# A change to a kernel

A Trainium2 kernel in raw Bass. Each change is traced through the code before it is run; then its result is given, and at the end why.

## The inputs

From the reference program:

~~~python
kernel_name = 'mk_recurrent_d1_jaxref_r2_4894c2'
_drawn_inputs = setup_inputs
def setup_inputs(seed: int=0):
    np.random.seed(seed)
    _w = jnp.asarray
    def _L0_attn_setup():
        import jax, jax.numpy as jnp
        import numpy as np
        LN_EPS = 1e-05
        key = jax.random.key(seed)
        ks = jax.random.split(key, 5)
        B, S, E, H = (4, 512, 512, 16)
        sd = E ** (-0.5)
        return {'x': jax.random.normal(ks[0], (B, S, E), jnp.float32), 'Wq': jax.random.normal(ks[1], (E, E), jnp.float32) * sd, 'Wk': jax.random.normal(ks[2], (E, E), jnp.float32) * sd, 'Wv': jax.random.normal(ks[3], (E, E), jnp.float32) * sd, 'bias_table': jax.random.normal(ks[4], (2 * S - 1, H), jnp.float32) * 0.02, 'ln_gamma': jnp.ones((E,), jnp.float32), 'ln_beta': jnp.zeros((E,), jnp.float32)}
    _L0_attn_in = _L0_attn_setup()
    def _L0_ffn_setup():
        import jax, jax.numpy as jnp
        import numpy as np
        import math
        BETA = 0.9
        THRESHOLD = 1.0
        NUM_STEPS = 5
        ALPHA = 2.0
        @jax.custom_vjp
        def spike_fn(u):
            return (u > 0).astype(u.dtype)
        def _spike_fwd(u):
            return (spike_fn(u), u)
        def _spike_bwd(u, g):
            s = jnp.pi / 2.0 * ALPHA * u
            return (g * (ALPHA / 2.0) / (1.0 + s * s),)
        spike_fn.defvjp(_spike_fwd, _spike_bwd)
        key = jax.random.key(seed)
        k1, k2, k3 = jax.random.split(key, 3)
        n_embd = 512
        x = jax.random.normal(k1, (4, 1024, n_embd), dtype=jnp.float32)
        W_fc = jax.random.normal(k2, (4 * n_embd, n_embd), dtype=jnp.float32) / math.sqrt(n_embd)
        W_proj = jax.random.normal(k3, (n_embd, 4 * n_embd), dtype=jnp.float32) / math.sqrt(4 * n_embd)
        return {'x': x, 'W_fc': W_fc, 'W_proj': W_proj}
    _L0_ffn_in = _L0_ffn_setup()
    _d = {'L0_attn_x': _L0_attn_in['x'], 'L0_attn_Wq': _L0_attn_in['Wq'], 'L0_attn_Wk': _L0_attn_in['Wk'], 'L0_attn_Wv': _L0_attn_in['Wv'], 'L0_attn_bias_table': _L0_attn_in['bias_table'], 'L0_attn_ln_gamma': _L0_attn_in['ln_gamma'], 'L0_attn_ln_beta': _L0_attn_in['ln_beta'], 'L0_ffn_W_fc': _L0_ffn_in['W_fc'], 'L0_ffn_W_proj': _L0_ffn_in['W_proj']}
    _x0 = _d['L0_attn_x']
    _d['L0_attn_x'] = jax.random.normal(jax.random.fold_in(jax.random.key(seed), 1), (8, 1024, 512), dtype=_x0.dtype)
    del _x0
    return _d
def setup_inputs(seed=0):
    import zlib
    import numpy as np
    out = dict(_drawn_inputs(seed))
    spreads = {'L0_attn_ln_gamma': (1.0, 0.2), 'L0_attn_ln_beta': (0.0, 0.1)}
    factors = {'L0_attn_Wq': 6.036, 'L0_attn_Wk': 5.863}
    for name, (base, spread) in spreads.items():
        noise = np.random.default_rng([zlib.crc32(name.encode()), seed]).standard_normal(out[name].shape)
        drawn = base * np.exp(spread * noise) if base else spread * noise
        out[name] = jnp.asarray(drawn.astype(out[name].dtype))
    for name, factor in factors.items():
        out[name] = (out[name] * factor).astype(out[name].dtype)
    return out
~~~

## The kernel

This version passes the check below. Parts that the changes do not touch are left out, as marked.

~~~python
import math
from contextlib import ExitStack
import numpy as np
import concourse.bass as bass
from concourse import mybir
ALU = mybir.AluOpType
ACT = mybir.ActivationFunctionType
F32 = mybir.dt.float32
F16 = mybir.dt.float16
BF16 = mybir.dt.bfloat16
I32 = mybir.dt.int32
AX = mybir.AxisListType.X
P = 128
BANK = 512
LN_EPS = 1e-5
STEPS = 5
BETA = 0.9
EXPONENT = 0x7F800000
EXP_LN_SET = 6
EB = 4
FB = 16
TERMS = ((0, 0), (0, 1), (1, 0))
def spike_thresholds():
    f = np.float32
    def spikes(y):
        mem, count = f(0.0), 0
        for _ in range(STEPS):
            mem = f(f(f(f(BETA) * mem) + y) - f(1.0 if mem > f(1.0) else 0.0))
            count += int(mem > f(1.0))
        return count
    found = []
    for n in range(1, STEPS + 1):
        low, high = f(0.0), f(2.0)
        while np.nextafter(low, high) < high:
            middle = f((low + high) / f(2.0))
            low, high = (low, middle) if spikes(middle) >= n else (middle, high)
        found.append(float(high))
    return found
def gate_steps():
    gates = [n / STEPS / (1.0 + math.exp(-n / STEPS)) for n in range(STEPS + 1)]
    return [b - a for a, b in zip(gates, gates[1:])]
def load_exp_ln_tables(nc, act):
    act.add_instruction(mybir.InstLoadActFuncSet(
        name=nc.get_next_instruction_name(), engine=mybir.EngineType.Activation,
        ins=[], outs=[], act_func_set_id=EXP_LN_SET))
def wait(eng, s, value):
    if not (isinstance(value, int) and value <= 0):
        eng.wait_ge(s, value)
class SpikingGate:
    def __init__(self, nc, ctx, d):
        self.nc, self.d = nc, d
        sem = lambda name: ctx.enter_context(nc.semaphore(name))
        sb = lambda name, shape: ctx.enter_context(nc.sbuf_tensor(name, shape, F32))
        self.recurrence_or_probs = sb("recurrence_or_probs", [P, 4, 4, 512])
        self.gate_or_tokens = sb("gate_or_tokens", [P, 12, 512])
        self.x_or_gate = sb("x_or_gate", [P, 4, 512])
        self.gamma_beta = sb("gamma_beta", [P, 2, 512])
        self.gamma, self.beta = self.gamma_beta[:, 0, :], self.gamma_beta[:, 1, :]
        self.y, self.spikes = self.recurrence_or_probs[:, 1], self.recurrence_or_probs[:, 2]
        self.product = self.spikes
        self.thresholds = spike_thresholds()
        self.further = gate_steps()
        self.gate = self.gate_or_tokens[:, 0:4]
        self.last_y = self.gate
        self.base = self.x_or_gate
        self.xT_first = self.gate_or_tokens[:, 4:12].rearrange("p a n -> p (a n)").bitcast(F16).rearrange(
            "p (a k s) -> p a k s", a=2, k=EB)
        self.y_ready = sem("y_ready")
        self.counted = sem("counted")
        self.gated = sem("gated")
        self.sig_done = sem("sig_done")
        self.norm_loaded = sem("norm_loaded")
        self.base_loaded = sem("base_loaded")
        self.multiplied = sem("multiplied")
        self.last_counted = sem("last_counted")
        self.gate_stored = sem("gate_stored")
    def load_base(self, eng, c):
        wait(eng, self.gate_stored, c * 32)
        eng.dma_start(self.base[:], self.d["x"].rearrange("(c t p) e -> c p t e", p=P, t=4)[c]).then_inc(self.base_loaded, 16)
    def multiply(self, c, t):
        pool, gate, product, done = self.nc.gpsimd, self.gate[:, t, :], self.product[:, t, :], (c * 4 + t) * 3
        if t == 0:
            pool.wait_ge(self.norm_loaded, 32)
            pool.wait_ge(self.base_loaded, c * 16 + 16)
        pool.wait_ge(self.gated, c * 4 + t + 1)
        self.nc.gpsimd.tensor_tensor(product, gate, self.beta, ALU.mult).then_inc(self.multiplied, 1)
        pool.wait_ge(self.multiplied, done + 1)
        self.nc.gpsimd.tensor_tensor(self.base[:, t, :], self.base[:, t, :], product, ALU.add).then_inc(self.multiplied, 1)
        pool.wait_ge(self.multiplied, done + 2)
        self.nc.gpsimd.tensor_tensor(gate, gate, self.gamma, ALU.mult).then_inc(self.multiplied, 1)
        pool.wait_ge(self.multiplied, done + 3)
    def last_step(self, n, gate):
        pool, NC = self.nc.gpsimd, self.d["x"].shape[0] // 512
        if n < 36:
            t, i, adds = n // 9, (n % 9 + 1) // 2, n % 9 and n % 9 % 2 == 0
            spare = self.last_y[:, 0, :] if t == 3 else gate[:, t + 1, :]
            if n == 0:
                pool.wait_ge(self.y_ready, NC * 4)
            if adds:
                self.nc.gpsimd.tensor_tensor(gate[:, t, :], gate[:, t, :], spare, ALU.add).then_inc(self.last_counted, 1)
            else:
                self.nc.gpsimd.tensor_scalar(spare if i else gate[:, t, :], self.last_y[:, t, :], self.thresholds[i],
                                             self.further[i], ALU.is_ge, ALU.mult).then_inc(self.last_counted, 1)
            pool.wait_ge(self.last_counted, n + 1)
        else:
            t, m = (n - 36) // 3, (n - 36) % 3
            if n == 36:
                pool.wait_ge(self.base_loaded, NC * 16)
            if m == 0:
                op = self.nc.gpsimd.tensor_tensor(self.last_y[:, t, :], gate[:, t, :], self.beta, ALU.mult)
            elif m == 1:
                op = self.nc.gpsimd.tensor_tensor(self.base[:, t, :], self.base[:, t, :], self.last_y[:, t, :], ALU.add)
            else:
                op = self.nc.gpsimd.tensor_tensor(gate[:, t, :], gate[:, t, :], self.gamma, ALU.mult)
            op.then_inc(self.multiplied, 1)
            pool.wait_ge(self.multiplied, (NC - 1) * 12 + n - 35)
    def store(self, eng, c, gate=None):
        eng.wait_ge(self.multiplied, c * 12 + 12)
        for name, tiles in (("gate", self.gate if gate is None else gate), ("base", self.base[:])):
            eng.dma_start(self.d[name].rearrange("(c t p) e -> c p t e", p=P, t=4)[c], tiles).then_inc(self.gate_stored, 16)
    def count_spikes(self, c, t, i):
        dve, y, spikes = self.nc.vector, self.y[:, t, :], self.spikes[:, t, :]
        if i == 0:
            dve.wait_ge(self.y_ready, c * 4 + t + 1)
            wait(dve, self.multiplied, c * 12)
            op = self.nc.vector.tensor_scalar(spikes, y, self.thresholds[0], None, ALU.is_ge)
        else:
            dve.wait_ge(self.counted, c * 20 + t * STEPS + i)
            op = self.nc.vector.scalar_tensor_tensor(spikes, y, self.thresholds[i], spikes, ALU.is_ge, ALU.add)
        op.then_inc(self.counted, 1)
    def gate_tile(self, c, t):
        dve, gate = self.nc.vector, self.gate[:, t, :]
        dve.wait_ge(self.sig_done, c * 12 + t * 3 + 3)
        self.nc.vector.scalar_tensor_tensor(gate, self.spikes[:, t, :], 1.0 / STEPS, gate,
                                            ALU.mult, ALU.mult).then_inc(self.gated, 1)
    def sigmoid(self, c, t, i):
        act, gate = self.nc.scalar, self.gate[:, t, :]
        if i == 0:
            act.wait_ge(self.counted, c * 20 + t * STEPS + STEPS)
            if t == 0:
                wait(act, self.gate_stored, c * 32)
            op = self.nc.scalar.activation(gate, self.spikes[:, t, :], ACT.Exp, scale=-1.0 / STEPS)
        else:
            act.wait_ge(self.sig_done, c * 12 + t * 3 + i)
            if i == 1:
                op = self.nc.scalar.activation(gate, gate, ACT.Ln, bias=1.0)
            else:
                op = self.nc.scalar.activation(gate, gate, ACT.Exp, scale=-1.0)
        op.then_inc(self.sig_done, 1)
HEADS = 16
HD = 32
HG = 4
S = 1024
TB = S // P
SLOT_STEPS = 16
SCALE = 512.0 ** -0.5
TW = S
TABLE_COLS = S - 1 + P
ROWS = 3 * HD
TILE_LAG = 3
WEIGH_LAG = 3
TURN_AT = {c * 8 + 5 + (c == 0) + h: (c + 1, 2 * h) for c in range(15) for h in range(2)}
FIRST_TILES = 2 * (SLOT_STEPS - TILE_LAG)
FIRST_QK_MID = {14 * 8 + 6: 1}
FIRST_QK_END = {14 * 8 + 5: 0, 14 * 8 + 6: 2, 14 * 8 + 7: 3}
SQUARE_AT = {14: (0, 0), 15: (1, 0), 16: (2, 0)}
QKV_AT = {22: 0, 23: 1, 30: 2}
QKV_LO_AT = {23: 0, 30: 1, 31: 2}
TURNS_AT = ({4: (0, 1), 5: (2, 3)}, {3: (0, 1), 4: (2, 3)})
TURNS_LO_AT = ({5: (0, 1), 6: (2, 3)}, {4: (0, 1), 5: (2, 3)})
GATES_AT = ({4: (0,), 5: (1,), 6: (2,)}, {4: (0,), 6: (1, 2)})
class FirstGroup:
    def __init__(self, nc, ctx):
        self.nc = nc
        sem = lambda name: ctx.enter_context(nc.semaphore(name))
        shared = ctx.enter_context(nc.sbuf_tensor("x_or_queries", [P, 3, 4, 512], F32))
        half = lambda i: shared[:, i].rearrange("p a n -> p (a n)").bitcast(F16)
        self.x_in, self.xn = shared[:, 0], shared[:, 1]
        self.xn_part = half(2).rearrange("p (a t n) -> p a t n", a=2, t=4)
        self.turns = shared[:, 0].rearrange("p a n -> p (a n)").rearrange("p (j t n) -> p j t n", j=4, t=2)
        self.turn_part = half(1).rearrange("p (a j t n) -> p a j t n", a=2, j=4, t=2)
        self.nat = half(0).rearrange("p (w a s) -> p w a s", w=2, a=2)
        self.qst = half(1).rearrange("p (j s) -> p j s", j=HG)
        self.kst = half(2).rearrange("p (j s) -> p j s", j=HG)
        self.ones_set = sem("first_ones_set")
        self.qk_ps = sem("qk_ps")
        self.qk_hi = sem("qk_hi")
        self.qk_read = sem("qk_read")
        self.stacked = [sem(f"stacked{j}") for j in range(HG)]
        self.nmax = ctx.enter_context(nc.sbuf_tensor("nmax", [P, 2, HG, TB], F32))
        self.den = ctx.enter_context(nc.sbuf_tensor("den", [P, 2, HG, TB], F32))
        self.lnd = ctx.enter_context(nc.sbuf_tensor("lnd", [P, 2, HG, 4], F32))
        self.sub = ctx.enter_context(nc.sbuf_tensor("sub", [P, 3, HG, 4], F32))
        self.unit = ctx.enter_context(nc.sbuf_tensor("unit", [P, HG, 4], F32))
        self.subT = ctx.enter_context(nc.sbuf_tensor("subT", [P, 2, 4, HG, HD], F16))
        self.sub_rows = ctx.enter_context(nc.sbuf_tensor("sub_rows", [P, 2, 512], F16))
        self.sub_set = sem("sub_set")
        self.ln_done = sem("ln_done")
        self.sub_step = sem("sub_step")
        self.rows_ps = sem("rows_ps")
        self.rows_read = sem("rows_read")
        self.rows_loaded = [sem(f"rows_loaded{i}") for i in range(2)]
        self.s_done = sem("s_done")
        self.max_done = sem("max_done")
        self.sum_done = sem("sum_done")
    def of_tile(self, i):
        return i % 16 // 4, i // 16 * 4 + i % 4
    def set_constants(self, pool):
        self.nc.gpsimd.memset(self.unit[:], 1.0).then_inc(self.sub_set, 1)
        self.nc.gpsimd.memset(self.subT[:], 0.0).then_inc(self.sub_set, 1)
        pool.wait_ge(self.sub_set, 2)
    def subtracted(self, pool, G, par, half):
        n, sub, step = G * 2 + half, self.sub, self.sub_step
        base = n * 6
        pool.wait_ge(self.ln_done, n + 1)
        wait(pool, self.rows_ps, n - 1)
        wait(pool, step, base)
        columns = lambda r: self.subT[:, half, :, :, r].rearrange("p q j -> p j q")
        self.nc.gpsimd.tensor_tensor(sub[:, 0], self.nmax[:, par, :, half * 4:half * 4 + 4], self.lnd[:, half],
                                     ALU.subtract).then_inc(step, 1)
        for r in range(2):
            pool.wait_ge(step, base + 2 * r + 1)
            self.nc.gpsimd.tensor_tensor(columns(r), sub[:, r], self.unit[:], ALU.mult).then_inc(step, 1)
            pool.wait_ge(step, base + 2 * r + 2)
            self.nc.gpsimd.tensor_tensor(sub[:, r + 1], sub[:, r], columns(r), ALU.subtract).then_inc(step, 1)
        pool.wait_ge(step, base + 5)
        self.nc.gpsimd.tensor_tensor(columns(2), sub[:, 2], self.unit[:], ALU.mult).then_inc(step, 1)
    def ln_sums(self, act, G, par, half):
        act.wait_ge(self.sum_done, G * 32 + half * 16 + 16)
        self.nc.scalar.activation(self.lnd[:, half], self.den[:, par, :, half * 4:half * 4 + 4], ACT.Ln).then_inc(self.ln_done, 1)
    def rows(self, pe, bank, identh, G, half):
        pe.wait_ge(self.sub_step, (G * 2 + half) * 6 + 6)
        for q in range(4):
            last = self.nc.tensor.matmul(bank[:, q * P:(q + 1) * P], self.subT[:, half, q].rearrange("p j r -> p (j r)"),
                                         identh[:], start=True, stop=True)
        last.then_inc(self.rows_ps, 1)
    def take_rows(self, dve, bank, G, half):
        dve.wait_ge(self.rows_ps, G * 2 + half + 1)
        wait(dve, self.rows_loaded[half], G * 64)
        self.nc.vector.tensor_copy(self.sub_rows[:, half, :], bank).then_inc(self.rows_read, 1)
    def load_rows(self, sp, qst, G, half):
        sp.wait_ge(self.rows_read, G * 2 + half + 1)
        for j in range(HG):
            sp.dma_start(qst[ROWS:ROWS + SUBTRACTED, j, half * 512:(half + 1) * 512],
                         self.sub_rows[j * HD:j * HD + SUBTRACTED, half, :]).then_inc(self.rows_loaded[half], 16)
    def stack(self, sp, nat, qst, kst):
        for j in range(HG):
            rows = slice(j * HD, (j + 1) * HD)
            for dst, at, src, part in ((qst, 0, 0, 0), (kst, 0, 1, 0), (qst, 1, 0, 0),
                                       (kst, 1, 1, 1), (qst, 2, 0, 1), (kst, 2, 1, 0)):
                sp.dma_start(dst[at * HD:(at + 1) * HD, j, :], nat[rows, src, part, :]).then_inc(self.stacked[j], 16)
PAIRS = FB // 2
HALF = 256
RINGW = 3
PRODUCTS = 7
FROM_A12, FROM_S2, FROM_S3, FROM_S1, FROM_S4, FROM_A22 = 1, 2, 3, 4, 5, 6
TURN_3, TURN_2, TURN_1, TURN_4 = 0, 1, 2, 3
def feed_forward(nc, d, w, spiking, first, NC):
    TURNED = 2 * 4 * EB * 16
    LAST = NC * PAIRS - 1
    with ExitStack() as ctx:
        sb = lambda name, shape, dt: ctx.enter_context(nc.sbuf_tensor(name, shape, dt))
        pt = lambda name, shape, dt: ctx.enter_context(nc.psum_tensor(name, shape, dt))
        sem = lambda name: ctx.enter_context(nc.semaphore(name))
        ident = w["ident"]
        y_ready = spiking.y_ready
        x_in, xn, xn_part = first.x_in, first.xn, first.xn_part
        turns = first.turns
        turn_part = first.turn_part
        xnT = sb("xnT_part", [P, 2, 2, EB, 512], F16)
        other = spiking.recurrence_or_probs[:, 0].rearrange("p a n -> p (a n)").bitcast(F16)
        xnS = [sb("xnS_part", [P, 2, 4, 2, HALF], F16),
               other.rearrange("p (a j k s) -> p a j k s", a=2, j=4, k=2)]
        stats = sb("stats", [P, 4, 6], F32)
        mv = sb("mv", [P, 4, 2], F32)
        rs = sb("rs", [P, 8, 4], F32)
        snap = sb("snap", [P, 3, HALF], F32)
        u = sb("u", [P, 2, 512], F32)
        hid = sb("hid", [P, 2, 512], F32)
        hid_part = sb("hid_part", [P, 4, 2, 512], F16)
        ones = sb("ones", [P, P], BF16)
        norms = sb("norms", [P, 12], F32)
        work = sb("work", [P, 24], F32)
        rows, known = d["tableT"].shape
        table = sb("table", [rows, d["table_ext"].shape[1]], F32)
        y = spiking.y
        ps_y = pt("ps_y", [P, 4, BANK], F32)
        ps_fc = pt("ps_fc", [P, 2, BANK], F32)
        ps_t = pt("ps_t", [P, 2, BANK], F32)
        s_first = xnT[:, NC % 2].rearrange("p a k n -> p (a k n)").bitcast(F32).rearrange("p (i s) -> p i s", i=2)
        first_bank = lambda k: (ps_t if k < 2 else ps_fc)[:, k % 2, :]
        sum_a, sum_b, sum_c = ps_fc[:, 0, :HALF], ps_fc[:, 1, :HALF], ps_fc[:, 1, HALF:]
        u11, u12, u21, u22 = u[:, 0, :HALF], u[:, 0, HALF:], u[:, 1, :HALF], u[:, 1, HALF:]
        loaded = [sem(f"loaded{n}") for n in range(11)]
        ones_set = sem("ones_set")
        ident_step = sem("ident_step")
        squared = sem("squared")
        summed = sem("summed")
        normed = [sem(f"normed{i}") for i in range(3)]
        rooted = [sem(f"rooted{i}") for i in range(3)]
        scale_step = [sem(f"scale_step{i}") for i in range(3)]
        inverted = sem("inverted")
        fc_largest = sem("fc_largest")
        fc_summed = sem("fc_summed")
        fc_hi = sem("fc_hi")
        fc_lo = sem("fc_lo")
        fc_stored = [sem(f"fc_stored{i}") for i in range(RINGW)]
        fc_loaded = [sem(f"fc_loaded{i}") for i in range(RINGW)]
        pr_hi = sem("pr_hi")
        pr_lo = sem("pr_lo")
# ... lines 311 to 353 left out
        def quarter(p, i, h):
            at = p % 2 * HALF + i * P
            return raw_fc[p // 2][:, 2 * h:2 * h + 2, at:at + P]
# ... lines 357 to 363 left out
        def made_into(p, m, part):
            if m == 0:
                return w["fc"][:, p % RINGW, 0:2, part]
            if m == 1:
                return w["fc"][:, p % RINGW, FROM_A22, part]
            return w["fc"][:, p % RINGW, 2 * m - 2:2 * m, part]
        SCALE_FC, SCALE_PR, SCALE_Q, SCALE_K, SCALE_V = 12, 13, 14, 15, 16
        FC, PROJ, QKV = 0, 1, 2
        STEPS_OF = (3, 4, 6)
        def square_of(n):
            if n < 4:
                return ring[:, n * 2048:(n + 1) * 2048]
            if n < 8:
                return flat(w["pr"][:, 1, 4 * (n - 4):4 * (n - 4) + 4, :]).bitcast(BF16)
            return flat(w["qkv"[n - 8]][:, 1]).bitcast(BF16)
        def made_in(s):
            return len(range(s, PAIRS, RINGW))
# ... lines 381 to 389 left out
            def load_x(c):
                if c == 1:
                    sp.wait_ge(xs_ps, 4)
                sp.dma_start(x_in[:], d["x"].rearrange("(c t p) e -> c p t e", p=P, t=4)[c]).then_inc(x_loaded, 16)
# ... lines 394 to 402 left out
            def load_qkv(m, name):
                sp.dma_start(raw_qkv[m], d[name].rearrange("(k p) n -> p k n", p=P)).then_inc(loaded[8 + m], 16)
# ... lines 405 to 518 left out
            def take_bank(i):
                if last_read[i]:
                    pe.wait_ge(*last_read[i])
# ... lines 522 to 655 left out
            def first_rows():
                pe.wait_ge(first.max_done, FIRST_TILES)
                first.rows(pe, ps_t[:, 0, :], w["identh"], 0, 0)
# ... lines 659 to 719 left out
            def square_piece(n):
                act.wait_ge(loaded[n], 16)
                nc.scalar.activation(square_of(n), flat(raw_fc[n] if n < 4 else raw_pr[n - 4]), ACT.Square).then_inc(squared, 1)
            def square_part(m, k):
                if k == 0:
                    act.wait_ge(loaded[8 + m], 16)
                nc.scalar.activation(square_of(8 + m)[:, k * BANK:(k + 1) * BANK], raw_qkv[m][:, k, :], ACT.Square).then_inc(squared, 1)
# ... lines 727 to 743 left out
            def store_quarters(p):
                act.wait_ge(fc_lo, p * 4 + 4)
                nc.scalar.dma_start(d["fc_made"][p], w["fc"][:, p % RINGW].rearrange("p i a k n -> p (i a k n)")).then_inc(fc_stored[p % RINGW], 16)
# ... lines 747 to 754 left out
            def projection_hi(f):
                if f == 0:
                    act.wait_ge(scale_step[PROJ], STEPS_OF[PROJ])
                nc.scalar.activation(w["pr"][:, 0, f, :], raw_pr[f // 4][:, f % 4, :], ACT.Copy,
                                     scale=work[:, SCALE_PR:SCALE_PR + 1]).then_inc(pr_hi, 1)
            def qkv_hi(m, k):
                if m == 0 and k == 0:
                    act.wait_ge(scale_step[QKV], STEPS_OF[QKV])
                c = SCALE_Q + m
                nc.scalar.activation(w["qkv"[m]][:, 0, k, :], raw_qkv[m][:, k, :], ACT.Copy, scale=work[:, c:c + 1]).then_inc(w_hi, 1)
            def root(c):
                act.wait_ge(stat_ready, c * 9 + 9)
                nc.scalar.activation(rs[:, 1, :], rs[:, 0, :], ACT.Ln).then_inc(var_logged, 1)
                act.wait_ge(var_logged, c + 1)
                nc.scalar.activation(rs[:, 2, :], rs[:, 1, :], ACT.Exp, scale=-0.5).then_inc(rstd_guess, 1)
            def first_hi(k):
                act.wait_ge(xt_ps, k + 1)
                nc.scalar.activation(xnT[:, 0, 0, k, :], first_bank(k), ACT.Copy).then_inc(xt_hi, 1)
            def first_turn_hi(j):
                act.wait_ge(xs_ps, j + 1)
                nc.scalar.activation(xnS[0][:, 0, j].rearrange("p k s -> p (k s)"), ps_y[:, j, :], ACT.Copy).then_inc(xs_hi, 1)
            def part_hi(c, t):
                act.wait_ge(xn_ready, c * 4 + t + 1)
                if t == 0:
                    wait(act, xt_turned, (c - 1) * TURNED)
                nc.scalar.activation(xn_part[:, 0, t, :], xn[:, t, :], ACT.Copy).then_inc(xn_hi, 1)
            def turned_hi(c, j):
                if j == 0:
                    act.wait_ge(turns_made, c * 4 + 4)
                    act.wait_ge(xn_lo, c * 4)
                nc.scalar.activation(turn_part[:, 0, j], turns[:, j], ACT.Copy).then_inc(turn_hi, 1)
# ... lines 786 to 794 left out
            def fetch_x(c):
                act.wait_ge(turn_lo, (c - 1) * 4)
                nc.scalar.dma_start(x_in[:], d["x"].rearrange("(c t p) e -> c p t e", p=P, t=4)[c]).then_inc(x_loaded, 16)
# ... lines 798 to 821 left out
            def snapshot(n, i):
                act.wait_ge(multiplied, n * PRODUCTS + (1, 3, 5)[i])
                if n:
                    act.wait_ge(combined, (n - 1) * 3 + (1, 3, 2)[i])
                nc.scalar.activation(snap[:, i, :], sum_a, ACT.Copy).then_inc(snapped, 1)
            def take_sum(n):
                act.wait_ge(multiplied, n * PRODUCTS + 6)
                wait(act, sq_done, 2 * n - 1)
                nc.scalar.activation(u12, sum_a, ACT.Copy).then_inc(snapped, 1)
# ... lines 831 to 968 left out
        def _(dve):
            def largest(which, c, bank):
                nc.vector.tensor_reduce(norms[:, c:c + 1], bank, AX, ALU.max).then_inc(normed[which], 1)
            def largest_fc(q):
                dve.wait_ge(summed, q + 1)
                nc.vector.tensor_reduce(norms[:, 8 + q:9 + q], ps_y[:, q, :], AX, ALU.max).then_inc(fc_largest, 1)
            def at_least(which, columns):
                dve.wait_ge(normed[which], len(columns))
                for c in columns:
                    nc.vector.tensor_scalar(norms[:, c:c + 1], norms[:, c:c + 1], 1e-18, None, ALU.max).then_inc(normed[which], 1)
# ... lines 979 to 985 left out
            def quarters_lo(p, m):
                dve.wait_ge(fc_hi, p * 4 + m + 1)
                nc.vector.scalar_tensor_tensor(made_into(p, m, 1), made_from(p, m), work[:, SCALE_FC:SCALE_FC + 1], made_into(p, m, 0),
                                               ALU.mult, ALU.subtract).then_inc(fc_lo, 1)
            def projection_lo(f):
                dve.wait_ge(pr_hi, f + 1)
                nc.vector.scalar_tensor_tensor(w["pr"][:, 1, f, :], raw_pr[f // 4][:, f % 4, :], work[:, SCALE_PR:SCALE_PR + 1],
                                               w["pr"][:, 0, f, :], ALU.mult, ALU.subtract).then_inc(pr_lo, 1)
            def qkv_lo(m, k):
                c = SCALE_Q + m
                dve.wait_ge(w_hi, m * 4 + k + 1)
                nc.vector.scalar_tensor_tensor(w["qkv"[m]][:, 1, k, :], raw_qkv[m][:, k, :], work[:, c:c + 1], w["qkv"[m]][:, 0, k, :],
                                               ALU.mult, ALU.subtract).then_inc(w_lo, 1)
            def scale_fc():
                dve.wait_ge(fc_largest, 4)
                largest(FC, 0, norms[:, 8:12])
                at_least(FC, (0,))
                powers_of_two(FC, 8, 1, 2)
                dve.wait_ge(scale_step[FC], 2)
                nc.vector.tensor_scalar(work[:, SCALE_FC:SCALE_FC + 1], work[:, 17:18], 4.0, None, ALU.mult).then_inc(scale_step[FC], 1)
            def scale_proj():
                dve.wait_ge(summed, 8)
                largest(PROJ, 1, ps_t[:, 0, :])
                at_least(PROJ, (1,))
                powers_of_two(PROJ, 9, 1, 2)
                nc.vector.tensor_tensor(work[:, 21:22], work[:, 8:9], work[:, 8:9], ALU.mult).then_inc(scale_step[PROJ], 1)
                dve.wait_ge(scale_step[PROJ], 3)
                nc.vector.tensor_scalar(work[:, SCALE_PR:SCALE_PR + 1], work[:, 18:19], 256.0, None, ALU.mult).then_inc(scale_step[PROJ], 1)
                nc.vector.scalar_tensor_tensor(w["unscale"][:, 0:1], work[:, 21:22], 1.0 / (16.0 * 256.0), work[:, 9:10],
                                               ALU.mult, ALU.mult).then_inc(scale_step[PROJ], 1)
            def scale_qkv():
                at_least(QKV, (4, 5, 2))
                dve.wait_ge(normed[QKV], 6)
                nc.vector.reciprocal(norms[:, 6:7], norms[:, 4:5]).then_inc(inverted, 1)
                dve.wait_ge(inverted, 1)
                nc.vector.tensor_tensor(norms[:, 3:4], norms[:, 5:6], norms[:, 6:7], ALU.mult).then_inc(normed[QKV], 1)
            def spread_qkv():
                powers_of_two(QKV, 10, 2, 3)
                nc.vector.tensor_copy(work[:, SCALE_Q:SCALE_Q + 1], work[:, 11:12]).then_inc(scale_step[QKV], 1)
                nc.vector.tensor_copy(w["unscale"][:, 1:2], work[:, 10:11]).then_inc(scale_step[QKV], 1)
                dve.wait_ge(scale_step[QKV], 2)
                nc.vector.tensor_copy(work[:, SCALE_V:SCALE_V + 1], work[:, 19:20]).then_inc(scale_step[QKV], 1)
                nc.vector.tensor_copy(work[:, SCALE_K:SCALE_K + 1], work[:, 20:21]).then_inc(scale_step[QKV], 1)
            def grow_table():
                dve.wait_ge(table_loaded, 16)
                nc.vector.tensor_copy(table[:, known:], table[:, known - 1:known].broadcast_to([rows, table.shape[1] - known])
                                      ).then_inc(table_grown, 1)
            def statistics(c, t):
                if t == 0:
                    dve.wait_ge(x_loaded, c * 16 + 16)
                wait(dve, stat_ready, (c - 1) * 9 + t + 5)
                nc.vector.bn_stats(stats[:, t, :], x_in[:, t, :]).then_inc(stat_ready, 1)
            def variances(c):
                wait(dve, xn_ready, c * 4)
                dve.wait_ge(stat_ready, c * 9 + 4)
                nc.vector.memset(rs[:, 7, :], 0.0)
                for t in range(4):
                    nc.vector.bn_aggr(mv[:, t, :], stats[:, t, :]).then_inc(stat_ready, 1)
                dve.wait_ge(stat_ready, c * 9 + 8)
                wait(dve, newton, c * 4)
                nc.vector.tensor_scalar(rs[:, 0, :], mv[:, :, 1], LN_EPS, None, ALU.add).then_inc(stat_ready, 1)
            def refine(c):
                dve.wait_ge(rstd_guess, c + 1)
                nc.vector.tensor_tensor(rs[:, 3, :], rs[:, 2, :], rs[:, 2, :], ALU.mult).then_inc(newton, 1)
                dve.wait_ge(newton, c * 4 + 1)
                nc.vector.tensor_tensor(rs[:, 4, :], rs[:, 3, :], rs[:, 0, :], ALU.mult).then_inc(newton, 1)
                dve.wait_ge(newton, c * 4 + 2)
                nc.vector.tensor_scalar(rs[:, 5, :], rs[:, 4, :], -0.5, 1.5, ALU.mult, ALU.add).then_inc(newton, 1)
                dve.wait_ge(newton, c * 4 + 3)
                nc.vector.tensor_tensor(rs[:, 6, :], rs[:, 5, :], rs[:, 2, :], ALU.mult).then_inc(newton, 1)
            def normalise(c, t):
                if t == 0:
                    dve.wait_ge(newton, c * 4 + 4)
                    if c == 1:
                        dve.wait_ge(xt_ps, 4)
                        dve.wait_ge(turns_made, 4)
                    wait(dve, xs_ps, c * 4)
                nc.vector.tensor_scalar(xn[:, t, :], x_in[:, t, :], mv[:, t, 0:1], rs[:, 6, t:t + 1],
                                        ALU.subtract, ALU.mult).then_inc(xn_ready, 1)
            def first_lo(k):
                dve.wait_ge(xt_hi, k + 1)
                nc.vector.tensor_tensor(xnT[:, 0, 1, k, :], first_bank(k), xnT[:, 0, 0, k, :], ALU.subtract).then_inc(xt_lo, 1)
            def first_turn_lo(j, n):
                dve.wait_ge(xs_hi, n + 1)
                nc.vector.tensor_tensor(xnS[0][:, 1, j].rearrange("p k s -> p (k s)"), ps_y[:, j, :],
                                        xnS[0][:, 0, j].rearrange("p k s -> p (k s)"), ALU.subtract).then_inc(xs_lo, 1)
            def part_lo(c, t):
                dve.wait_ge(xn_hi, (c - 1) * 4 + t + 1)
                if t == 0:
                    wait(dve, xt_turned, (c - 1) * TURNED)
                nc.vector.tensor_tensor(xn_part[:, 1, t, :], xn[:, t, :], xn_part[:, 0, t, :], ALU.subtract).then_inc(xn_lo, 1)
            def turned_lo(c, j):
                dve.wait_ge(turn_hi, (c - 1) * 4 + j + 1)
                nc.vector.tensor_tensor(turn_part[:, 1, j], turns[:, j], turn_part[:, 0, j], ALU.subtract).then_inc(turn_lo, 1)
            def first_qk_lo(q):
                which, half = q // 2, q % 2
                dve.wait_ge(first.qk_hi, q + 1)
                nc.vector.scalar_tensor_tensor(first.nat[:, which, 1, half * 512:(half + 1) * 512], ps_t[:, q % 2, :],
                                               SCALE if which == 0 else 1.0, first.nat[:, which, 0, half * 512:(half + 1) * 512],
                                               ALU.mult, ALU.subtract).then_inc(first.qk_read, 1)
            def first_max(n, s):
                i = (n - LAST + PAIRS - 2) * 4 + s
                if not 0 <= i < FIRST_TILES:
                    return
                j, st = first.of_tile(i)
                dve.wait_ge(first.s_done, i + 1)
                if i == 0:
                    dve.wait_ge(multiplied, (NC - 1) * PAIRS * PRODUCTS)
                    dve.wait_ge(xt_stored, (NC - 1) * 32)
                wait(dve, first.sum_done, i - 1)
                nc.vector.tensor_scalar(s_first[:, i % 2, :], ps_t[:].rearrange("p a n -> p (a n)"), -1.0, None, ALU.mult, ALU.min,
                                        accum_out=first.nmax[:, 0, j, st:st + 1]).then_inc(first.max_done, 1)
            def first_rows_read():
                first.take_rows(dve, ps_t[:, 0, :], 0, 0)
            def square(nf):
                if nf < 0:
                    return
                f = nf % 2
                if f:
                    dve.wait_ge(combined, nf // 2 * 3 + 3)
                else:
                    dve.wait_ge(combined, nf // 2 * 3 + 1)
                    dve.wait_ge(snapped, nf // 2 * 4 + 4)
                wait(dve, hi_done, nf - 1)
                wait(dve, lo_done, nf - 1)
                nc.vector.scalar_tensor_tensor(hid[:, f, :], u[:, f, :], 0.0, u[:, f, :], ALU.max, ALU.mult).then_inc(sq_done, 1)
            def hid_lo(nf):
                if nf < 0:
                    return
                f = nf % FB
                dve.wait_ge(hi_done, nf + 1)
                nc.vector.tensor_tensor(hid_part[:, f % 4, 1, :], hid[:, f % 2, :], hid_part[:, f % 4, 0, :],
                                        ALU.subtract).then_inc(lo_done, 1)
            def combine(n, i):
                out, bank, m = ((u11, sum_b, 0), (u22, sum_c, 2), (u21, sum_c, 1))[i]
                dve.wait_ge(multiplied, n * PRODUCTS + (2, 4, 7)[i])
                dve.wait_ge(snapped, n * 4 + (1, 3, 2)[i])
                nc.vector.tensor_tensor(out, bank, snap[:, m, :], ALU.add).then_inc(combined, 1)
            def count(n, q):
                c, p = n // PAIRS, n % PAIRS
                if c == 0 or not 2 <= p < 6:
                    return
                spiking.count_spikes(c - 1, p - 2, q)
            def step(n):
                c, p = n // PAIRS, n % PAIRS
                ahead, late = c < NC - 1, c == 0
                square(2 * n - 1)
                first_max(n - 1, 3)
                if ahead and p == 0 + late:
                    statistics(c + 1, 0)
                count(n, 0)
                if ahead and p == 3 + late:
                    part_lo(c + 1, 2)
                if c and p == 7:
                    spiking.gate_tile(c - 1, 3)
                combine(n, 0)
                hid_lo(2 * n - 2)
                first_max(n, 0)
                if 1 <= n <= PAIRS:
                    projection_lo(2 * n - 2)
                    projection_lo(2 * n - 1)
                if ahead and p == 0 + late:
                    for t in range(1, 4):
                        statistics(c + 1, t)
                if ahead and p == 1 + late:
                    refine(c + 1)
                    normalise(c + 1, 0)
                    normalise(c + 1, 1)
                count(n, 1)
                if ahead and p == 2 + late:
                    part_lo(c + 1, 0)
                if ahead and p == 3 + late:
                    part_lo(c + 1, 3)
                if c and p in GATES_AT[ahead]:
                    for t in GATES_AT[ahead][p]:
                        spiking.gate_tile(c - 1, t)
                count(n, 2)
                if n in QKV_LO_AT:
                    for k in range(3):
                        qkv_lo(QKV_LO_AT[n], k)
                hid_lo(2 * n - 1)
                first_max(n, 1)
                if n < PAIRS - 1:
                    quarters_lo(n + 1, 0)
                if ahead and p == 1 + late:
                    normalise(c + 1, 2)
                count(n, 3)
                combine(n, 1)
                if ahead and p == 0 + late:
                    variances(c + 1)
                if n < PAIRS - 1:
                    for m in range(1, 4):
                        quarters_lo(n + 1, m)
                if ahead and p == 1 + late:
                    normalise(c + 1, 3)
                count(n, 4)
                if ahead and p == 2 + late:
                    part_lo(c + 1, 1)
                if ahead and p in TURNS_LO_AT[c > 0]:
                    for j in TURNS_LO_AT[c > 0][p]:
                        turned_lo(c + 1, j)
                if n in QKV_LO_AT:
                    qkv_lo(QKV_LO_AT[n], 3)
                if n in FIRST_QK_MID:
                    first_qk_lo(FIRST_QK_MID[n])
                if n == 2 * PAIRS + 1:
                    for m in range(2):
                        dve.wait_ge(summed, 9 + m)
                        largest(QKV, *((4, ps_t[:, 1, :]), (5, ps_t[:, 0, :]))[m])
                if n == 2 * PAIRS + 2:
                    dve.wait_ge(summed, 11)
                    largest(QKV, 2, ps_t[:, 1, :])
                    scale_qkv()
                if n == 2 * PAIRS + 4:
                    spread_qkv()
                square(2 * n)
                first_max(n, 2)
                combine(n, 2)
                if n == 0:
                    scale_proj()
                if n in FIRST_QK_END:
                    first_qk_lo(FIRST_QK_END[n])
            nc.vector.memset(ones[:], 1.0).then_inc(ones_set, 1)
            for t in range(4):
                statistics(0, t)
            variances(0)
            refine(0)
            for t in range(4):
                normalise(0, t)
            largest_fc(0)
            largest_fc(1)
            first_lo(0)
            first_lo(1)
            largest_fc(2)
            first_lo(2)
            first_lo(3)
            largest_fc(3)
            scale_fc()
            for m in range(4):
                quarters_lo(0, m)
            for n, j in enumerate((TURN_2, TURN_3, TURN_1, TURN_4)):
                first_turn_lo(j, n)
            grow_table()
            for n in range(LAST + 1):
                step(n)
            square(2 * LAST + 1)
            hid_lo(2 * LAST)
            hid_lo(2 * LAST + 1)
            first_rows_read()
SUBTRACTED = 3
VALUES = {0: (0, 0), 2: (0, 1), 4: (1, 0), 6: (1, 1)}
QUERY_KEYS = {12: (0, 0), 14: (0, 1), 16: (1, 0), 18: (1, 1), 20: (2, 0), 22: (2, 1), 24: (3, 0), 26: (3, 1)}
SUM_VALUES, ROWS_1, ROWS_0, OUT_1, OUT_0 = 8, 10, 27, 28, 30
LAST_OUT_1, LAST_OUT_0, LAST_STATISTICS = 20, 23, {24: 0, 25: 1, 26: 2, 27: 3}
ADDED_LATE = 3
STATISTICS = {0: 0, 1: 1, 2: 2, 3: 3}
ROUNDS, NEWTON, HALF_EXPONENT = 3, {19: 0, 20: 1, 21: 2}, 1.8352578702531598e-20
NORMALISE = ({21: 0, 23: 1}, {19: 2, 21: 3})
LAST_NORMALISE = {1: 2, 3: 3}
LAST_GATE = {(-1, 1): range(0, 9), (0, 11): range(9, 12), (0, 12): range(12, 15), (1, 9): range(15, 18), (1, 10): range(18, 21),
             (1, 11): range(21, 24), (1, 12): range(24, 27), (2, 9): range(27, 30), (2, 10): range(30, 33), (2, 11): range(33, 36),
             (2, 12): range(36, 39), (3, 9): range(39, 42), (3, 10): range(42, 45), (3, 11): range(45, 48)}
CONSTS = 1 + TB - 1
FIRST_VALUES = {h: (h // 4, h // 2 % 2, h % 2) for h in range(8)}
LOG_0 = 11
PROBS = 4
RING = 3
AHEAD = 2 * (SLOT_STEPS - TILE_LAG)
def attention(nc, d, w, spiking, first, NB):
    NG = 4 * NB
    NC = 2 * NB
    with ExitStack() as ctx:
        sb = lambda name, shape, dt: ctx.enter_context(nc.sbuf_tensor(name, shape, dt))
        pt = lambda name, shape, dt: ctx.enter_context(nc.psum_tensor(name, shape, dt))
        sem = lambda name: ctx.enter_context(nc.semaphore(name))
        xT = sb("xT", [P, 2, EB, S], F16)
        toep = sb("toep", [P, 2, HG, TW], F32)
        qst = [first.qst, sb("qst", [P, HG, S], F16)]
        kst = [first.kst, sb("kst", [P, HG, S], F16)]
        nat = first.nat
        val = sb("val", [P, 2, TB, P], F32)
        prob = spiking.recurrence_or_probs
        s_sb = sb("s_sb", [P, 4, S], F32)
        nmax, den = first.nmax, first.den
        identh = w["identh"]
        outT = sb("outT", [P, 2, 512], F32)
        tok = spiking.gate_or_tokens
        before_key = sb("before_key", [P, TB, TB], F32)
        far = sb("far", [P, HG], F32)
        prefix = sb("prefix", [P, 2, TB], F32)
        gate_t = spiking.x_or_gate
        base_t = sb("base_t", [P, 4, 512], F32)
        fst = sb("fst", [P, 2, 4, 6], F32)
        fmv = sb("fmv", [P, 2, 4, 2], F32)
        frs = sb("frs", [P, 2, 8, 4], F32)
        s_ps = pt("s_ps", [P, RING, S], F32)
        acc = pt("acc", [P, BANK], F32)
        misc = pt("misc", [P, BANK], F32)
        consts = sem("consts")
        kst_ones = sem("kst_ones")
        const_loaded = sem("const_loaded")
        xt_loaded = [sem(f"xt_loaded{i}") for i in range(2)]
        stacked = first.stacked
        toep_loaded = [sem(f"toep_loaded{i}") for i in range(2)]
        qk_ps, qk_hi, qk_read = first.qk_ps, first.qk_hi, first.qk_read
        v_ps = sem("v_ps")
        v_read = sem("v_read")
        sub_step, rows_read, rows_loaded = first.sub_step, first.rows_read, first.rows_loaded
        s_done, max_done, sum_done = first.s_done, first.max_done, first.sum_done
        st_done = sem("st_done")
        p_done = sem("p_done")
        pv_done = sem("pv_done")
        biased = sem("biased")
        late_biased = sem("late_biased")
        last_loaded = [sem(f"last_loaded{i}") for i in range(4)]
        pre_ps = sem("pre_ps")
        pre_read = sem("pre_read")
        acc_read = sem("acc_read")
        tr_ps = sem("tr_ps")
        tr_read = sem("tr_read")
        fin_stat = sem("fin_stat")
        fin_log = sem("fin_log")
        fin_bits = sem("fin_bits")
        fin_guess = sem("fin_guess")
        fin_newton = sem("fin_newton")
        fin_centred = sem("fin_centred")
        fin_norm = sem("fin_norm")
        fin_loaded = [sem(f"fin_loaded{i}") for i in range(4)]
        out_stored = [sem(f"out_stored{i}") for i in range(3)]
        block = ctx.enter_context(nc.Block())
        def slots(eng, slot):
            slot(-1, 3)
            for hg in range(HG):
                slot(0, hg)
            for b in range(1, NB - 1):
                for hg in range(HG):
                    slot(b, hg)
            for hg in range(HG):
                slot(NB - 1, hg)
        class Slot:
            def __init__(self, b, hg):
                self.b, self.hg = b, hg
                self.g = b * HG + hg
                fixed = isinstance(b, int)
                self.main = not fixed or self.g >= 0
                self.scores = not fixed or -1 <= self.g < NG - 1
                self.project = not fixed or self.g < NG - 2
                self.prev = not fixed or self.g >= 1
                self.par = hg % 2
                self.next_b, self.next_hg = (b, hg + 1) if hg < 3 else (b + 1, 0)
                self.ahead_hg = (hg + 2) % HG
                self.new_batch = hg == 2 and self.project
                self.values = {}
                if self.g == 0:
                    self.values = FIRST_VALUES
                elif self.scores and self.main:
                    self.values = {h: (self.g + 1, c, part) for h, (c, part) in VALUES.items()}
                self.last = self.g == NG - 1
                self.out_1, self.out_0 = (LAST_OUT_1, LAST_OUT_0) if self.last else (OUT_1, OUT_0)
                self.finish = b >= 1
                self.done, self.step = (b - 1) * 2 + hg // 2, hg % 2
                self.normalise = LAST_NORMALISE if self.last else NORMALISE[self.step]
            def tiles(self, k):
                if k < TILE_LAG:
                    return (self.g, self.par, 2 * (k + SLOT_STEPS - TILE_LAG)) if self.main else None
                return (self.g + 1, 1 - self.par, 2 * (k - TILE_LAG)) if self.scores and self.main else None
# ... lines 1352 to 1358 left out
        def toep_uses(b, hg):
            return b * 2 + hg // 2 + 1
        def before(b, hg):
            return (b, hg - 1) if hg else (b - 1, 3)
        LAST_TILE = NG * 32 - 1 - AHEAD
        def tile_item(n):
            return n if n < AHEAD else 2 * n - AHEAD + 1
        def pair_item(m):
            return AHEAD + m + min(m, LAST_TILE + 1)
        def item_buffer(x):
            return x % 2 if x < AHEAD else x % RING
# ... lines 1370 to 1382 left out
        def bias_width(k):
            return min(512, (k % 8 + 1) * P - k // 8 * 512)
        def add_count(g, k):
            return g * 12 + (k + 1 if k < 8 else k - 3)
        def added_late(g, k):
            return isinstance(g, int) and g == NG - 1 and k >= ADDED_LATE
        def prelude_bank(n):
            return (misc, 0, spiking.xT_first) if n % 2 else (s_ps[:, RING - 1, :BANK], 1, spiking.xT_first)
        def last_weighed(b, hg, h):
            k = h // 2 - WEIGH_LAG
            return (b, hg, k) if k >= 0 else (*before(b, hg), SLOT_STEPS + k)
# ... lines 1394 to 1403 left out
            def load_tile(n):
                wait(sp, fin_norm, n - 3)
                for dst, name in ((gate_t, "gate"), (base_t, "base")):
                    sp.dma_start(dst[:, n % 4, :], tiles(name)[n]).then_inc(fin_loaded[n % 4], 16)
            def store_tile(F, t):
                sp.wait_ge(fin_norm, F * 4 + t + 1)
                sp.dma_start(tiles("out")[F * 4 + t], tok[:, (F + 1) % 3 * 4 + t, :]).then_inc(out_stored[F % 3], 16)
                if F < 2 * NB - 2:
                    load_tile(F * 4 + t + 4)
            def load_last():
                sp.wait_ge(sum_done, NG * 32)
                for t in range(4):
                    for name, at in (("gate", 0), ("base", 512)):
                        sp.dma_start(s_sb[:, t, at:at + 512], tiles(name)[NC * 4 - 4 + t]).then_inc(last_loaded[t], 16)
# ... lines 1418 to 1470 left out
            def take_misc(spare=0):
                if last_use[spare]:
                    pe.wait_ge(*last_use[spare])
# ... lines 1474 to 1512 left out
            def rows(G, half):
                take_misc()
                first.rows(pe, misc, identh, G, half)
                last_use[0] = (rows_read, G * 2 + half + 1)
# ... lines 1517 to 1603 left out
            def exp_pair(s, k, second):
                m = s.g * 32 + 2 * k + second
                act.wait_ge(st_done, m + 1)
                wait(act, pv_done, s.g * SLOT_STEPS + k - PROBS + 1)
                nc.scalar.activation(prob[:, k % PROBS, 2 * second:2 * second + 2, :].rearrange("p j n -> p (j n)"),
                                     s_ps[:, item_buffer(pair_item(m)), :], ACT.Exp).then_inc(p_done, 1)
# ... lines 1610 to 1621 left out
            def take_last():
                F, hg = 2 * NB - 1, HG - 1
                act.wait_ge(tr_ps, NG * 2)
                nc.scalar.activation(tok[:, (F + 1) % 3 * 4:(F + 1) % 3 * 4 + 4, hg * P:(hg + 1) * P],
                                     misc[:].rearrange("p (q e) -> p q e", q=4), ACT.Copy).then_inc(tr_read, 1)
# ... lines 1627 to 1671 left out
            def take_v(g, c):
                dve.wait_ge(v_ps, g * 2 + c + 1)
                wait(dve, pv_done, (g - 1) * SLOT_STEPS - 4 * (1 - c))
                nc.vector.tensor_scalar(val[:, g % 2, c * 4:c * 4 + 4, :].rearrange("p a n -> p (a n)"), misc[:],
                                        w["unscale"][:, 1:2], None, ALU.mult).then_inc(v_read, 1)
            def take_values(s):
                dve.wait_ge(const_loaded, 64)
                dve.wait_ge(pre_ps, s.g + 1)
                nc.vector.tensor_scalar(prefix[:, s.par, :], misc[:, :TB], far[:, s.hg:s.hg + 1], None,
                                        ALU.mult).then_inc(pre_read, 1)
# ... lines 1682 to 1871 left out
def attention_gated_by_spikes(nc, x, fcT, prT, qT, kT, vT, tableT, gamma, beta, out):
    tokens = x.shape[0]
    xnT = nc.dram_tensor("xnT", [tokens // 512, 2, EB * P, 512], F16).ap()
    fc_made = nc.dram_tensor("fc_made", [PAIRS, P, PRODUCTS * 2 * 2 * P], F16).ap()
    gate = nc.dram_tensor("gate", [tokens, EB * P], F32).ap()
    base = nc.dram_tensor("base", [tokens, EB * P], F32).ap()
    table_ext = nc.dram_tensor("table_ext", [tableT.shape[0], TABLE_COLS], F32).ap()
    table_rows = nc.dram_tensor("table_rows", [tableT.shape[0], P, TABLE_COLS], F32).ap()
    d = dict(x=x, fcT=fcT, prT=prT, qT=qT, kT=kT, vT=vT, tableT=tableT, gamma=gamma, beta=beta,
             table_ext=table_ext, table_rows=table_rows, xnT=xnT, fc_made=fc_made, gate=gate, base=base, out=out)
    with ExitStack() as ctx:
        sb = lambda name, shape, dt: ctx.enter_context(nc.sbuf_tensor(name, shape, dt))
# ... lines 1884 to 1889 left out
        with ExitStack() as stage:
            w["fc"] = stage.enter_context(nc.sbuf_tensor("w_fc", [P, RINGW, PRODUCTS, 2, 2, P], F16))
            w["pr"] = stage.enter_context(nc.sbuf_tensor("w_pr", [P, 2, FB, 512], F16))
            feed_forward(nc, d, w, spiking, first, tokens // 512)
        attention(nc, d, w, spiking, first, tokens // S)
def kernel(**inputs):
# ... lines 1896 to 1912 left out
    for name, a in laid_out.items():
        a = _np.ascontiguousarray(a)
        arrays[name] = a
        args.append(nc.dram_tensor(name, a.shape, _mybir.dt.from_np(a.dtype), kind="ExternalInput").ap())
    tokens, width = laid_out["in_x"].shape
    args.append(nc.dram_tensor("result", (tokens, width), _mybir.dt.float32, kind="ExternalOutput").ap())
# ... lines 1919 to 1922 left out
~~~

## The check

Each version is built for the chip and then run in the instruction-level simulator with its race detector on. The run must end, and the outputs must be finite and agree with the reference within bounds. A version can fail by a data race, a semaphore race, a deadlock, NaN or inf, wrong values, a read of memory that it has not written, or a refusal by the build. The simulator fills memory that was never written with NaN and refuses most reads of bytes that still belong to an earlier tile. The race detector takes semaphore waits and drains, with what follows from them, as order. Queue order serves between TensorE's matmuls and transposes, except in the row-tile case below; on another engine it does not order a compute instruction's write after an earlier compute instruction's read, whatever the distance. It also counts as data races, when nothing orders them, two engines on one PSUM bank and 32-partition quadrant, reads included; two matmuls from different row tiles of one tiling mode into one bank and quadrant; and two Pool instructions in which different Q7 cores both read or both write the same 16 partitions, the cores being counted from each operand's start partition. A wait on an engine's compute instruction covers its earlier compute instructions. Most reads of SBUF or PSUM bytes last written under another tensor's name are refused, padding included.

## Change 1, to the kernel above

~~~diff
--- before.py
+++ after.py
@@ -167,7 +167,8 @@
 QKV_AT = {22: 0, 23: 1, 30: 2}
 QKV_LO_AT = {23: 0, 30: 1, 31: 2}
 TURNS_AT = ({4: (0, 1), 5: (2, 3)}, {3: (0, 1), 4: (2, 3)})
-TURNS_LO_AT = ({5: (0, 1), 6: (2, 3)}, {4: (0, 1), 5: (2, 3)})
+TURNS_LO_MID = ({6: 1}, {5: 1})
+TURNS_LO_LATE = ({5: (0,), 6: (2, 3)}, {4: (0,), 5: (2, 3)})
 GATES_AT = ({4: (0,), 5: (1,), 6: (2,)}, {4: (0,), 6: (1, 2)})
 class FirstGroup:
     def __init__(self, nc, ctx):
@@ -1134,6 +1135,8 @@
                 if ahead and p == 0 + late:
                     statistics(c + 1, 0)
                 count(n, 0)
+                if n - 1 in QKV_LO_AT:
+                    qkv_lo(QKV_LO_AT[n - 1], 3)
                 if ahead and p == 3 + late:
                     part_lo(c + 1, 2)
                 if c and p == 7:
@@ -1141,6 +1144,8 @@
                 combine(n, 0)
                 hid_lo(2 * n - 2)
                 first_max(n, 0)
+                if n in QKV_LO_AT:
+                    qkv_lo(QKV_LO_AT[n], 0)
                 if 1 <= n <= PAIRS:
                     projection_lo(2 * n - 2)
                     projection_lo(2 * n - 1)
@@ -1159,18 +1164,19 @@
                 if c and p in GATES_AT[ahead]:
                     for t in GATES_AT[ahead][p]:
                         spiking.gate_tile(c - 1, t)
+                if ahead and p in TURNS_LO_MID[c > 0]:
+                    turned_lo(c + 1, TURNS_LO_MID[c > 0][p])
                 count(n, 2)
                 if n in QKV_LO_AT:
-                    for k in range(3):
-                        qkv_lo(QKV_LO_AT[n], k)
+                    qkv_lo(QKV_LO_AT[n], 1)
                 hid_lo(2 * n - 1)
                 first_max(n, 1)
                 if n < PAIRS - 1:
                     quarters_lo(n + 1, 0)
                 if ahead and p == 1 + late:
                     normalise(c + 1, 2)
+                combine(n, 1)
                 count(n, 3)
-                combine(n, 1)
                 if ahead and p == 0 + late:
                     variances(c + 1)
                 if n < PAIRS - 1:
@@ -1181,11 +1187,11 @@
                 count(n, 4)
                 if ahead and p == 2 + late:
                     part_lo(c + 1, 1)
-                if ahead and p in TURNS_LO_AT[c > 0]:
-                    for j in TURNS_LO_AT[c > 0][p]:
+                if ahead and p in TURNS_LO_LATE[c > 0]:
+                    for j in TURNS_LO_LATE[c > 0][p]:
                         turned_lo(c + 1, j)
                 if n in QKV_LO_AT:
-                    qkv_lo(QKV_LO_AT[n], 3)
+                    qkv_lo(QKV_LO_AT[n], 2)
                 if n in FIRST_QK_MID:
                     first_qk_lo(FIRST_QK_MID[n])
                 if n == 2 * PAIRS + 1:
~~~

### Trace

1. The diff, hunk by hunk.
- Hunk 1: `TURNS_LO_AT` is replaced by `TURNS_LO_MID` (turn 1) and `TURNS_LO_LATE` (turns 0, 2, 3). Touches `turn_lo`, `turn_hi`, `turn_part`.
- Hunk 2: `qkv_lo(m, 3)` moves to step n+1, just after `count(n, 0)`. Touches `w_hi`, `w_lo`, `w["qkv"[m]][:, 1, 3]`, `raw_qkv`.
- Hunk 3: `qkv_lo(m, 0)` moves up, after `first_max(n, 0)`.
- Hunk 4: `turned_lo(c+1, 1)` is placed before `count(n, 2)`; the middle position keeps only `qkv_lo(m, 1)`; `combine(n, 1)` and `count(n, 3)` swap. Touches `combined`, `counted`, `sum_c`, `u22`.
- Hunk 5: late turns come from `TURNS_LO_LATE`; the late position issues `qkv_lo(m, 2)`.
All edits are in the vector program. Shapes and operands are unchanged.

2. Trip numbers. Tokens are 8 × 1024, so NC = 16, PAIRS = 8, LAST = 127, n = 8c + p.

3. Order of `turned_lo`. For c = 0: p = 5 late j = 0; p = 6 mid j = 1, late j = 2, 3. For c > 0: p = 4 late j = 0; p = 5 mid j = 1, late j = 2, 3. Does each j run once and in order, so that `turn_lo` counts keep their meaning? The order is 0, 1, 2, 3 in both cases and the total stays 4 per chunk. The last trip with `ahead` is c = 14: n = 116 and 117, waits `turn_hi` ≥ 57, then 58, 59, 60 (`(c - 1) * 4 + j + 1` with chunk 15). The counts agree with the earlier version.

4. Only j = 1 moved, and it moved later, from the end of p = 4 to the middle of p = 5. Its read is guarded by `dve.wait_ge(turn_hi, (c - 1) * 4 + j + 1)`, and scalar makes turns 0 and 1 at `TURNS_AT` p = 3, earlier still. Can a consumer of `turn_lo` now block something the vector engine needs before mid p = 5? The printed consumer is `fetch_x`: `act.wait_ge(turn_lo, (c - 1) * 4)`, a multiple of 4, met by j = 3, whose position is unchanged. The next writer of `xn` (aliased with `turn_part`) is `normalise` at p = 1 of the next chunk, behind `wait(dve, xs_ps, c * 4)`, also unchanged. The TensorE transposes that consume `turn_part` are left out.

5. Order of `qkv_lo`, with `QKV_LO_AT = {23: 0, 30: 1, 31: 2}`.
- n = 23: (0,0), (0,1), (0,2). n = 24 start: (0,3).
- n = 30: (1,0), (1,1), (1,2). n = 31 start: (1,3), then (2,0), (2,1), (2,2). n = 32 start: (2,3).
The sequence is still m-major, twelve increments of `w_lo`. Each waits `w_hi` ≥ 4m + k + 1, which covers the hi write it subtracts. `SCALE_Q + m` in `work` is written by `spread_qkv` at n = 20, and scalar waits `scale_step[QKV]` ≥ 6 before its first hi, so the scale is ordered through `w_hi`.

6. Does the earlier `qkv_lo(m, 0)` deadlock? It now stands after `combine(n, 0)` and `hid_lo(2n-2)`, before `combine(n, 1)`. Scalar makes the hi parts at `QKV_AT = {22: 0, 23: 1, 30: 2}`. For m = 0 the hi parts come at step 22 and the lo at 23; for m = 1 at 23 and 30; for m = 2 at 30 and 31. Each hi set is at least one scalar step ahead. At vector step 31 the wait is `w_hi` ≥ 9, raised in scalar step 30. By then the vector engine has issued all of step 30 and `square(61)`, `combine(31, 0)`, `hid_lo(60)`. `hid_lo(60)` waits `hi_done` ≥ 61, itself behind `square(60)` at the end of step 30, so scalar has already gone far through its step 30. Scalar step 30 needs from the vector engine only work of step 30 or earlier, by the printed waits in `snapshot` (`combined` of n−1) and `take_sum` (`sq_done` ≥ 2n−1). The body of the scalar step is left out; the printed waits form no cycle.

7. Does the later `qkv_lo(m, 3)` break a reader or an overwrite? The lo half earlier holds the squares (`square_of(8 + m)` as bf16), read by the column sums; the vector engine waited `summed` ≥ 11 at n = 18, which orders those reads before any lo write. The remaining question is `raw_qkv[m]`: its allocation is left out. All three are squared by n = 16 (`SQUARE_AT`), so all three are resident together from then. Whatever reuses those bytes after step 31 has to be ordered behind the read `raw_qkv[2][:, 3, :]`, now at the start of step 32. Printed vector writes that come before it in step 32 are `square(63)` into `hid` and `statistics(5, 0)` into `stats`, and `count(32, 0)` is empty since p = 0; neither names `raw_qkv`. For (0,3) at n = 24 the same holds. A reuse by another engine keyed on an indirect count cannot be seen in the printed lines.

8. Could the wait in the moved (m,3) block? `w_hi` ≥ 4, 8, 12 were met in the earlier version one step sooner, so they hold on arrival.

9. The swap of `combine(n, 1)` and `count(n, 3)`. `combine(n, 1)` waits `multiplied` ≥ 7n + 4 and `snapped` ≥ 4n + 3, then writes `u22` from `sum_c` and `snap[:, 2]`. `count(n, 3)` waits only `counted`, a vector semaphore, and touches `spikes` and `y`. Did `combine` rely on an order that `count(n, 3)` gave it? The earlier readers of `u22` are `square(2n-1)` at the start of the step, reading `u[:, 1]`. That read is covered by `hid_lo(2n-1)`, which waits `hi_done` ≥ 2n, raised by scalar after it reads the result of `square(2n-1)`; `hid_lo(2n-1)` still precedes `combine(n, 1)`. The count runs only for c > 0 and 2 ≤ p < 6, so on the other trips `combine` already stood without it.

10. In the other direction, `count(n, 3)` waits `counted` ≥ 20c' + 5t + 3, its own chain, so the read of `spikes` after `count(n, 2)` is ordered. `count(n, 4)` waits for count 3. The increments of `combined` keep the order 0, 1, 2 and those of `counted` keep 0 to 4. The PSUM read of `sum_c` in `ps_fc` bank 1 keeps its own two waits, and the PE's later writes wait on `combined`, whose values are unchanged.

11. Side effects through transitive waits. The moved `turned_lo(…, 1)` carried a wait on `turn_hi`, a scalar semaphore, at the end of p = 4; j = 0 keeps a similar wait one count lower there. The vector instructions between the old and new place (`square`, `combine`, `count`, `gate_tile`, `part_lo`) each carry printed waits on their own producers. At c = 0, `part_lo(1, 2)` and `(1, 3)` sit at p = 4, before either position.

12. Weighing. Every semaphore keeps its total and its order of increments; no operand, shape or engine changes. No printed wait closes a cycle. The possible faults, by rank: a reuse of `raw_qkv[2]` racing the read now at step 32, then a deadlock through an unprinted scalar or sync wait on `turn_lo` = 2 or on `w_lo`. Neither follows from printed lines. The riskiest new access is `qkv_lo(2, 0)` early in step 31, closed by `dve.wait_ge(w_hi, m * 4 + k + 1)` with `QKV_AT[30] = 2`. The forecast is that the version passes.

Verdict before the run: it passes the check (chance of passing: 77 in 100).

### Result

The version passed the check. It also gave the right result on a Trainium2 chip.

## Why change 1 passed

A near version deadlocked:

~~~text
DeadlockException: Deadlock detected!
simulate(): machine quiescent with 10 timeline(s) still parked — deadlock:
  Core 0: DVE waits for ACT, ACT waits for DVE.
  Core 0: DVE is stuck at I-20609 (TensorScalarPtr, kernel.py:1085): qk_hi (Sem111) is 0 and must be >= 1. ACT I-16019 (Activation, kernel.py:805) would add 1, but ACT is stuck at it; 127 more instructions would add to it.
  Core 0: ACT is stuck at I-16019 (Activation, kernel.py:805): turn_lo (Sem186) is 59 and must be >= 60. DVE I-20615 (TensorTensor, kernel.py:1081) would add 1, but comes 3 instructions after I-20609, where DVE is stuck.
[cut]
~~~

From that version to this one:

~~~diff
--- before.py
+++ after.py
@@ -168,7 +168,6 @@
 QKV_LO_AT = {23: 0, 30: 1, 31: 2}
 TURNS_AT = ({4: (0, 1), 5: (2, 3)}, {3: (0, 1), 4: (2, 3)})
-TURNS_LO_EARLY = ({7: 3}, {6: 3})
 TURNS_LO_MID = ({6: 1}, {5: 1})
-TURNS_LO_LATE = ({5: 0, 6: 2}, {4: 0, 5: 2})
+TURNS_LO_LATE = ({5: (0,), 6: (2, 3)}, {4: (0,), 5: (2, 3)})
 GATES_AT = ({4: (0,), 5: (1,), 6: (2,)}, {4: (0,), 6: (1, 2)})
 class FirstGroup:
@@ -1139,6 +1138,4 @@
                 if n - 1 in QKV_LO_AT:
                     qkv_lo(QKV_LO_AT[n - 1], 3)
-                if ahead and p in TURNS_LO_EARLY[c > 0]:
-                    turned_lo(c + 1, TURNS_LO_EARLY[c > 0][p])
                 if ahead and p == 3 + late:
                     part_lo(c + 1, 2)
@@ -1192,5 +1189,6 @@
                     part_lo(c + 1, 1)
                 if ahead and p in TURNS_LO_LATE[c > 0]:
-                    turned_lo(c + 1, TURNS_LO_LATE[c > 0][p])
+                    for j in TURNS_LO_LATE[c > 0][p]:
+                        turned_lo(c + 1, j)
                 if n in QKV_LO_AT:
                     qkv_lo(QKV_LO_AT[n], 2)
~~~

Every edit reorders the vector program; each semaphore keeps its total and its order of increments. The fragile place is turn 3 in the last `ahead` chunk, c = 14. The message shows that scalar's `qk_hi` instruction I-16019 waits for `turn_lo` ≥ 60, that is 15 chunks × 4 turns; this wait is in left-out lines, likely because `first.nat` shares bytes with `turns`. The vector engine waits for that `qk_hi` in `first_qk_lo(0)`, issued at the end of n = 14·8 + 5 = 117 by `FIRST_QK_END`.

`TURNS_LO_LATE` keeps `5: (2, 3)` for c > 0, so `turned_lo(15, 3)` is issued in step 117 before `first_qk_lo(0)`, as under `TURNS_LO_AT`. The near version put turn 3 at p = 6 through `TURNS_LO_EARLY`, the start of step 118. `turn_lo` stopped at 56 + 3 = 59, DVE parked on `dve.wait_ge(first.qk_hi, q + 1)` with `qk_hi` at 0, and the sixtieth increment, I-20615, stood three instructions behind it.

The rule: an increment that another engine awaits ahead of a result must be issued before this engine's wait on that result. The cycle comes from the message; that VectorE and ScalarE queues are strict FIFO is stated in the Trainium skill, "PSUM — Partial Sum Buffer". No chip run of the near version is shown; a hang is likely.

The trace in hindsight. Steps 3 and 4 decided it: turns stay in order 0 to 3, only turn 1 moved, and turn 3, "whose position is unchanged", still brings `turn_lo` to 60 in step 117. Step 11 is false in its list: neither `part_lo` nor `gate_tile` stands between the old and the new place of turn 1. `part_lo` ends at p = 3 (p = 4 for c = 0); for c > 0 with `ahead`, `gate_tile` runs in p = 4 before the late turns, then at p = 6 and 7, and for c = 0 it does not run. The verdict does not depend on that list. The trace did not name the real constraint, scalar's wait for `turn_lo` ≥ 60 ahead of `qk_hi`, which is left out; step 4 tested only `fetch_x`. Steps 4, 6 and 7 rested on left-out lines: the TensorE transposes, the scalar step body, the allocation of `raw_qkv`. The pass settles the doubts of step 12 for this version: no race reported on `raw_qkv[2]`, no deadlock through `turn_lo` or `w_lo`.

To carry over. When an instruction that increments a semaphore moves later in one engine's program, list the waits it now passes and check whether the engine that meets them needs that increment first. Run the last `ahead` chunk separately, where one-off steps such as `FIRST_QK_END` join the loop.
